# Reordering of the per-step schedule in the encoder tower across the tensor, scalar and vector engines

A Trainium2 kernel in raw Bass, reviewed for correctness before it was run.

## The reference

~~~python
import numpy as np
import jax
import jax.numpy as jnp
def _softmax(x, axis=-1):
    return jax.nn.softmax(x, axis=axis)
def _gelu(x):
    return jax.nn.gelu(x, approximate=True)
def _silu(x):
    return jax.nn.silu(x)
def _sigmoid(x):
    return jax.nn.sigmoid(x)
def _layernorm(x, axis=-1, eps=1e-05):
    m = jnp.mean(x, axis=axis, keepdims=True)
    v = jnp.var(x, axis=axis, keepdims=True)
    return (x - m) / jnp.sqrt(v + eps)
def _scatter_add(tgt, idx, src, axis=0):
    return tgt.at[idx].add(src)
def _segment_sum(src, seg, n):
    return jax.ops.segment_sum(src, seg, n)
kernel_name = 'mk_lm_tower_d1_tok_ids512_r4_702f9e'
def setup_inputs(seed: int=0):
    np.random.seed(seed)
    _w = jnp.asarray
    def _rec_inputs():
        import jax
        import jax.numpy as jnp
        _rk = jax.random.key(seed)
        x = jax.random.randint(jax.random.fold_in(_rk, 1), (4, 512), 0, 32, jnp.int32)
        fside_BS_event_times = 49.562 + 29.0317 * jax.random.normal(jax.random.fold_in(_rk, 21), (4, 512), jnp.float32)
        mask_BS_i1_0 = jnp.where(jnp.ones((4, 512), dtype=bool), 1, 0).astype(jnp.int32)
        return (x, fside_BS_event_times, mask_BS_i1_0)
    x, fside_BS_event_times, mask_BS_i1_0 = _rec_inputs()
    def _L0_tok_setup():
        import jax, jax.numpy as jnp
        import numpy as np
        EPS = 1e-05
        NEG_INF = -1000000000.0
        def _layernorm(x, g, b):
            mu = x.mean(-1, keepdims=True)
            var = x.var(-1, keepdims=True)
            return (x - mu) / jnp.sqrt(var + EPS) * g + b
        def _time_encoding(t, d_model):
            i = jnp.arange(d_model)
            div_term = jnp.exp((2.0 * (i // 2)).astype(jnp.float32) * (-np.log(10000.0) / d_model))
            phase = t[..., None] * div_term
            return jnp.where(i % 2 == 0, jnp.sin(phase), jnp.cos(phase))
        key = jax.random.key(seed)
        B, S, D, H, L, V, PAD = (16, 256, 128, 4, 4, 32, 0)
        ks = jax.random.split(key, 12)
        event_times = jax.random.uniform(ks[0], (B, S), dtype=jnp.float32) * 100.0
        event_types = jax.random.randint(ks[1], (B, S), 0, V)
        non_pad_mask = jnp.ones((B, S), dtype=jnp.int32)
        type_emb = (jax.random.normal(ks[2], (V, D), dtype=jnp.float32) * 0.02).at[PAD].set(0.0)
        def w(k):
            return jax.random.normal(k, (H, L, D, D), dtype=jnp.float32) / np.sqrt(D)
        Wq, Wk, Wv, Wo = (w(ks[3]), w(ks[4]), w(ks[5]), w(ks[6]))
        zb = jnp.zeros((H, L, D), dtype=jnp.float32)
        return dict(event_types=event_types, event_times=event_times, non_pad_mask=non_pad_mask, type_emb=type_emb, Wq=Wq, bq=zb, Wk=Wk, bk=zb, Wv=Wv, bv=zb, Wo=Wo, bo=zb, ln_scale=jnp.ones((H, L, D), dtype=jnp.float32), ln_bias=zb, final_scale=jnp.ones((D,), dtype=jnp.float32), final_bias=jnp.zeros((D,), dtype=jnp.float32))
    _L0_tok_all = _L0_tok_setup()
    _L0_tok_in = {k: v for k, v in _L0_tok_all.items() if k in ('type_emb', 'Wq', 'bq', 'Wk', 'bk', 'Wv', 'bv', 'Wo', 'bo', 'ln_scale', 'ln_bias', 'final_scale', 'final_bias')}
    del _L0_tok_all
    def _L0_attn_setup():
        import jax, jax.numpy as jnp
        import numpy as np
        key = jax.random.key(seed)
        x = jax.random.normal(key, (4, 1024, 128), dtype=jnp.float32)
        return {'x': x}
    _L0_attn_all = _L0_attn_setup()
    _L0_attn_in = {k: v for k, v in _L0_attn_all.items() if k in ()}
    del _L0_attn_all
    def _L0_ffn_setup():
        import jax, jax.numpy as jnp
        import numpy as np
        CAPACITY_FACTOR = 1.2
        key = jax.random.key(seed)
        k1, k2, k3 = jax.random.split(key, 3)
        B, S, D, E = (8, 1024, 128, 16)
        x = jax.random.normal(k1, (B, S, D), dtype=jnp.float32)
        switch_w = jax.random.normal(k2, (E, D), dtype=jnp.float32) * 0.02
        switch_b = jnp.zeros((E,), dtype=jnp.float32)
        expert_w = jax.random.normal(k3, (E, D, D), dtype=jnp.float32) * 0.02
        expert_b = jnp.zeros((E, D), dtype=jnp.float32)
        return {'x': x, 'switch_w': switch_w, 'switch_b': switch_b, 'expert_w': expert_w, 'expert_b': expert_b}
    _L0_ffn_all = _L0_ffn_setup()
    _L0_ffn_in = {k: v for k, v in _L0_ffn_all.items() if k in ('switch_w', 'switch_b', 'expert_w', 'expert_b')}
    del _L0_ffn_all
    return {'x': x, 'fside_BS_event_times': fside_BS_event_times, 'mask_BS_i1_0': mask_BS_i1_0, 'L0_tok_type_emb': _L0_tok_in['type_emb'], 'L0_tok_Wq': _L0_tok_in['Wq'], 'L0_tok_bq': _L0_tok_in['bq'], 'L0_tok_Wk': _L0_tok_in['Wk'], 'L0_tok_bk': _L0_tok_in['bk'], 'L0_tok_Wv': _L0_tok_in['Wv'], 'L0_tok_bv': _L0_tok_in['bv'], 'L0_tok_Wo': _L0_tok_in['Wo'], 'L0_tok_bo': _L0_tok_in['bo'], 'L0_tok_ln_scale': _L0_tok_in['ln_scale'], 'L0_tok_ln_bias': _L0_tok_in['ln_bias'], 'L0_tok_final_scale': _L0_tok_in['final_scale'], 'L0_tok_final_bias': _L0_tok_in['final_bias'], 'L0_ffn_switch_w': _L0_ffn_in['switch_w'], 'L0_ffn_switch_b': _L0_ffn_in['switch_b'], 'L0_ffn_expert_w': _L0_ffn_in['expert_w'], 'L0_ffn_expert_b': _L0_ffn_in['expert_b']}
def reference(x, fside_BS_event_times, mask_BS_i1_0, L0_tok_type_emb, L0_tok_Wq, L0_tok_bq, L0_tok_Wk, L0_tok_bk, L0_tok_Wv, L0_tok_bv, L0_tok_Wo, L0_tok_bo, L0_tok_ln_scale, L0_tok_ln_bias, L0_tok_final_scale, L0_tok_final_bias, L0_ffn_switch_w, L0_ffn_switch_b, L0_ffn_expert_w, L0_ffn_expert_b):
    import jax
    import jax.numpy as jnp
    def _L0_tok_ref(event_types, event_times, non_pad_mask, type_emb, Wq, bq, Wk, bk, Wv, bv, Wo, bo, ln_scale, ln_bias, final_scale, final_bias):
        import jax, jax.numpy as jnp
        import numpy as np
        EPS = 1e-05
        NEG_INF = -1000000000.0
        def _layernorm(x, g, b):
            mu = x.mean(-1, keepdims=True)
            var = x.var(-1, keepdims=True)
            return (x - mu) / jnp.sqrt(var + EPS) * g + b
        def _time_encoding(t, d_model):
            i = jnp.arange(d_model)
            div_term = jnp.exp((2.0 * (i // 2)).astype(jnp.float32) * (-np.log(10000.0) / d_model))
            phase = t[..., None] * div_term
            return jnp.where(i % 2 == 0, jnp.sin(phase), jnp.cos(phase))
        D = type_emb.shape[1]
        L = Wq.shape[1]
        enc_input = _time_encoding(event_times, D) + type_emb[event_types]
        mask3 = non_pad_mask[:, None, :]
        scale = 1.0 / np.sqrt(D)
        def run_head(hp):
            wq, bq_, wk, bk_, wv, bv_, wo, bo_, g, b = hp
            x = enc_input
            for l in range(L):
                xn = _layernorm(x, g[l], b[l])
                q = xn @ wq[l] + bq_[l]
                k = xn @ wk[l] + bk_[l]
                v = xn @ wv[l] + bv_[l]
                scores = jnp.einsum('bqd,bkd->bqk', q, k) * scale
                scores = jnp.where(mask3 == 0, NEG_INF, scores)
                a = jax.nn.softmax(scores, axis=-1)
                o = jnp.einsum('bqk,bkd->bqd', a, v) @ wo[l] + bo_[l]
                x = x + o
            return x
        heads = jax.vmap(run_head)((Wq, bq, Wk, bk, Wv, bv, Wo, bo, ln_scale, ln_bias))
        return _layernorm(heads.mean(0), final_scale, final_bias)
    def _L0_attn_ref(x):
        import jax, jax.numpy as jnp
        import numpy as np
        raw_weights = jnp.einsum('btk,bsk->bts', x, x)
        weights = jax.nn.softmax(raw_weights, axis=2)
        y = jnp.einsum('bts,bsk->btk', weights, x)
        return y
    def _L0_ffn_ref(x, switch_w, switch_b, expert_w, expert_b):
        import jax, jax.numpy as jnp
        import numpy as np
        CAPACITY_FACTOR = 1.2
        B, S, D = x.shape
        E = switch_w.shape[0]
        N = B * S
        xf = x.reshape(N, D)
        logits = xf @ switch_w.T + switch_b
        probs = jax.nn.softmax(logits, axis=-1)
        route_probs = jnp.max(probs, axis=-1)
        routes = jnp.argmax(probs, axis=-1)
        oh = jax.nn.one_hot(routes, E, dtype=jnp.int32)
        pos = jnp.take_along_axis(jnp.cumsum(oh, axis=0), routes[:, None], axis=1)[:, 0] - 1
        capacity = int(CAPACITY_FACTOR * N / E)
        keep = pos < capacity
        buf = jnp.zeros((E, capacity, D), dtype=xf.dtype).at[routes, pos].set(xf)
        y = jnp.einsum('ecd,efd->ecf', buf, expert_w) + expert_b[:, None, :]
        gathered = y[routes, jnp.minimum(pos, capacity - 1)]
        out = jnp.where(keep[:, None], gathered, xf) * route_probs[:, None]
        return out.reshape(B, S, D)
    h = _L0_tok_ref(x, fside_BS_event_times, mask_BS_i1_0, L0_tok_type_emb, L0_tok_Wq, L0_tok_bq, L0_tok_Wk, L0_tok_bk, L0_tok_Wv, L0_tok_bv, L0_tok_Wo, L0_tok_bo, L0_tok_ln_scale, L0_tok_ln_bias, L0_tok_final_scale, L0_tok_final_bias)
    h = h + _L0_attn_ref(_layernorm(h, axis=-1))
    h = h + _L0_ffn_ref(_layernorm(h, axis=-1), L0_ffn_switch_w, L0_ffn_switch_b, L0_ffn_expert_w, L0_ffn_expert_b)
    return h
_drawn_inputs = setup_inputs
def setup_inputs(seed=0):
    import zlib
    import numpy as np
    out = dict(_drawn_inputs(seed))
    spreads = {'L0_tok_bq': (0.0, 0.421),
     'L0_tok_bk': (0.0, 0.8),
     'L0_tok_bv': (0.0, 0.1),
     'L0_tok_bo': (0.0, 0.1),
     'L0_tok_ln_scale': (1.0, 0.2),
     'L0_tok_ln_bias': (0.0, 0.1),
     'L0_tok_final_scale': (1.0, 0.2),
     'L0_tok_final_bias': (0.0, 0.1),
     'L0_ffn_switch_b': (0.0, 0.367),
     'L0_ffn_expert_b': (0.0, 0.8)}
    factors = {'L0_tok_type_emb': 4.087, 'L0_ffn_switch_w': 3.946, 'L0_ffn_expert_w': 8.0}
    for name, (base, spread) in spreads.items():
        noise = np.random.default_rng([zlib.crc32(name.encode()), seed]).standard_normal(out[name].shape)
        drawn = base * np.exp(spread * noise) if base else spread * noise
        out[name] = jnp.asarray(drawn.astype(out[name].dtype))
    for name, factor in factors.items():
        out[name] = (out[name] * factor).astype(out[name].dtype)
    return out
~~~

## The kernel before

This version passed the check below.

Parts that the change does not touch are left out, as marked.

~~~python
from contextlib import ExitStack
import numpy as np
import concourse.bass as bass
from concourse import mybir
F32 = mybir.dt.float32
F32R = mybir.dt.float32r
BF16 = mybir.dt.bfloat16
I32 = mybir.dt.int32
U32 = mybir.dt.uint32
ALU = mybir.AluOpType
ACT = mybir.ActivationFunctionType
AX = mybir.AxisListType
P = 128
B, S = 4, 512
NC = S // P
NT = B * NC
H, L, V, E = 4, 4, 32, 16
NG = H * L
NU = NG * B
CAP = int(1.2 * B * S / E)
EPS = 1e-5
NEG = -1e9
SCALE = 1.0 / np.sqrt(P)
BIG = 1.5 * 2.0 ** 23
TWO_PI = 2.0 * np.pi
# ... lines 26 to 28 left out
PI_MAX = 3.1415925
NORMS = [(0, "heads"), (0, "y"), (1, "heads"), (1, "y"), (2, "heads"), (2, "y"), (3, "heads"), (0, "x3"),
         (3, "y"), (1, "x3"), (2, "x3"), (3, "x3")]
TURNS = [(0, "y"), (1, "y"), (2, "y"), (0, "x3"), (3, "y"), (1, "x3"), (2, "x3"), (3, "x3")]
ROW_BQ, ROW_BK, ROW_BV, ROW_LNB, ROW_LNS, ROW_EB, ROW_SW, ROW_END = 0, 16, 32, 48, 64, 80, 96, 112
C_ID, C_IOTA, C_DIV, C_FOLD, C_TRI, C_END = 0, 128, 145, 209, 337, 465
# ... lines 35 to 47 left out
def tower(nc, ids, times, mask, type_emb, Wq, bq, Wk, bk, Wv, bv, Wo, bo, ln_scale, ln_bias,
          final_scale, final_bias, switch_w, switch_b, expert_w, expert_b, const, out):
    with ExitStack() as ctx:
        def sb(name, shape, dt=F32):
            return ctx.enter_context(nc.sbuf_tensor(name, shape, dt))
        def sem(name):
            return ctx.enter_context(nc.semaphore(name))
        bank = [ctx.enter_context(nc.psum_tensor(f"bank{i}", [P, 512], F32)) for i in range(8)]
        SC = bank[0:2]
        SA = bank[2:4]
        TB = bank[4]
        XB = bank[5]
        OB = [t[:, 0:258].rearrange("p (c d) -> p c d", c=2) for t in bank[6:8]]
        EW = [XB, XB, bank[2], bank[3]]
        EMB = [bank[i] for i in (1, 2, 6, 7)]
        LOGIT = TB[:, 0:NC * E].rearrange("p (c e) -> p c e", e=E)
        CUM = TB[:, 0:NC * E].rearrange("p (c e) -> p c e", e=E)
        K = sb("K", [P, C_END])
# ... lines 66 to 78 left out
        masked_all = sb("masked_all", [P, B])
        some_key = sb("some_key", [P, B])
        key_bias = sb("key_bias", [P, NT])
        fin_s = sb("fin_s", [P, P])
# ... lines 83 to 92 left out
        X = sb("X", [P, H, B, S])
# ... lines 94 to 109 left out
        zl = [sb(f"zl{i}", [P, S], F32R) for i in range(4)]
        th = [sb(f"th{i}", [P, S], F32R) for i in range(2)]
        tl = [sb(f"tl{i}", [P, S], F32R) for i in range(2)]
        val = [sb(f"val{i}", [P, NC, P + 1]) for i in range(4)]
# ... lines 114 to 156 left out
        v_ready, v_copied, t_ready, th_ready = map(sem, "v_ready v_copied t_ready th_ready".split())
        sa_ready, max_ready, inj_ready, row_ready, tl_ready = map(
            sem, "sa_ready max_ready inj_ready row_ready tl_ready".split())
        sc_ready, exp_done, av_done, rsum_ready, x_updated = map(
            sem, "sc_ready exp_done av_done rsum_ready x_updated".split())
# ... lines 162 to 170 left out
        def unit(g, j, ahead):
            gg, b = g + (j + ahead) // B, (j + ahead) % B
            if isinstance(gg, int) and not 0 <= gg < NG:
                return None
            return gg, b, gg * B + b
        def next_pair(g):
            return None if isinstance(g, int) and g + 1 >= NG else g + 1
        def last_pair(g):
            return isinstance(g, int) and g == NG - 1
        def at_least(eng, s, n):
            if not isinstance(n, int) or n > 0:
                eng.wait_ge(s, n)
        def apart(eng, s, n):
            at_least(eng, s, n)
            if not isinstance(n, int):
                eng.sem_inc(passed, 1)
        def run_steps(step):
# ... lines 188 to 200 left out
        def _(sp):
# ... lines 202 to 209 left out
            def step(g, j):
                gw = next_pair(g)
                if j == 0 and gw is not None:
# ... lines 213 to 217 left out
                    sp.dma_start(bo_row[:, :], bo.rearrange("h l d -> (h l) d")[bass.ds(i, 1), :]).then_inc(ld_w, 16)
                if isinstance(g, int) and g == -1 and j == 0:
                    sp.dma_start(ew[:, :, :], expert_w.rearrange("e f d -> f e d")).then_inc(ld_tail, 16)
                    sp.dma_start(fin_s[:, :], final_scale.unsqueeze(0).to_broadcast([P, P])).then_inc(ld_tail, 16)
                    sp.dma_start(fin_b[:, :], final_bias.unsqueeze(0).to_broadcast([P, P])).then_inc(ld_tail, 16)
                if isinstance(g, int) and (g, j) in ((-1, 1), (-1, 2), (-1, 3), (0, 0)):
                    b = g * B + j + 3
                    sp.wait_ge(x_ready, b + 1)
# ... lines 226 to 233 left out
        def _(pe):
# ... lines 235 to 239 left out
            pe.wait_ge(rows_ready, 1)
            pe.transpose(TB[:, 0:ROW_END], rows[:, :], K[0:ROW_END, C_ID:C_ID + ROW_END]).then_inc(cols_turned, 1)
            pe.wait_ge(onehot_ready, 1)
            for b in range(B):
# ... lines 244 to 248 left out
            def scores(u, kc):
# ... lines 250 to 254 left out
                o = SC[kc % 2][:, :]
                pe.matmul(o, zh[b][:, ks], th[b % 2][:, :], start=True, stop=False)
                pe.matmul(o, zh[b][:, ks], tl[b % 2][:, :], start=False, stop=False)
                pe.matmul(o, zl[b][:, ks], th[b % 2][:, :], start=False, stop=True).then_inc(sc_ready, 1)
            def times_values(u, kc):
                g, b, n = u
                at_least(pe, exp_done, NC * n + kc + 1)
                if kc == 0:
                    at_least(pe, x_updated, n)
                    if isinstance(g, int) and n == 0:
                        pe.wait_ge(x_ready, B)
                for c in range(NC):
# ... lines 267 to 269 left out
                mm.then_inc(av_done, 1)
            def rough_scores(u, c):
                g, b, n = u
                if c == 0:
                    at_least(pe, th_ready, n + 1)
                    if isinstance(g, int) and n == 0:
                        pe.wait_ge(x_ready, 2)
                at_least(pe, max_ready, NC * n + c - 1)
                pe.matmul(SA[c % 2][:, :], th[b % 2][:, c * P:(c + 1) * P], zh[b][:, :],
                          start=True, stop=True).then_inc(sa_ready, 1)
            def turn_z(u):
                g, b, n = u
                at_least(pe, z_ready, n + 1)
                at_least(pe, v_copied, n)
                for c in range(NC):
                    mm = pe.transpose(XB[:, c * P:(c + 1) * P], z[b % 2][:, c, :], ident)
                mm.then_inc(zt_ready, 1)
            def values(u):
                g, b, n = u
                at_least(pe, zt_copied, n + 1)
                at_least(pe, w_ready, g + 1)
                for c in range(NC):
                    mm = pe.matmul(XB[:, c * P:(c + 1) * P], zT[b][:, c * P:(c + 1) * P], wvo[:, :],
                                   start=True, stop=True)
                mm.then_inc(v_ready, 1)
            def project(u):
                g, b, n = u
                at_least(pe, zlo_ready, n + 1)
                at_least(pe, tl_ready, n)
                pe.matmul(TB[:, :], g_hi[:, :], zh[b][:, :], start=True, stop=False)
                pe.matmul(TB[:, :], g_hi[:, :], zl[b][:, :], start=False, stop=False)
                pe.matmul(TB[:, :], g_lo[:, :], zh[b][:, :], start=False, stop=True).then_inc(t_ready, 1)
            def inject(u):
                g, b, n = u
                at_least(pe, max_ready, NC * (n + 1))
                for c in range(NC):
                    mm = pe.matmul(TB[0:1, c * P:(c + 1) * P], mcol[:, c:c + 1], negident[:, :],
                                   start=False, stop=True, skip_group_check=True)
                mm.then_inc(inj_ready, 1)
            def fold_1(gw, n2):
                at_least(pe, fold_ready, gw + 1)
                at_least(pe, ld_w, 80 * (gw + 1))
                if n2:
                    at_least(pe, zt_copied, n2[2] + 1)
                for k in range(3):
                    mm = pe.matmul(XB[:, k * P:(k + 1) * P], w_raw[:, k, :], fold_t[:, :], start=True, stop=True)
                mm.then_inc(w1_ready, 1)
            def fold_2(gw):
                at_least(pe, w_til_ready, gw + 1)
                at_least(pe, v_copied, gw * B - 1)
                pe.matmul(XB[:, 0:P], w_til[:, 0, :], w_til[:, 1, :], start=True, stop=True)
                pe.matmul(XB[:, P:2 * P], w_til[:, 2, :], w_raw[:, 3, :], start=True, stop=True).then_inc(w2_ready, 1)
            def turn_experts(q):
                pe.wait_ge(ew_folded, 4)
                if q == 1:
                    pe.wait_ge(ew_ready, 1)
                if q == 2:
                    pe.wait_ge(max_ready, NC * NU)
                for k in range(4):
                    mm = pe.transpose(EW[q][:, k * P:(k + 1) * P], ew[:, 4 * q + k, :], ident)
                mm.then_inc(ew_turned, 1)
            def step(g, j):
                last, now, nxt, nxt2 = (unit(g, j, a) for a in (-1, 0, 1, 2))
                gw = next_pair(g)
                if j == 2 and gw is not None: fold_2(gw)
                if now: scores(now, 0)
                if last: times_values(last, 2)
                if nxt: rough_scores(nxt, 0)
                if j == 2 and gw is not None:
                    at_least(pe, w_ready, gw + 1)
                if last_pair(g) and j >= 2: turn_experts(2 * j - 4)
                if nxt2: turn_z(nxt2)
                if nxt: rough_scores(nxt, 1)
                if last: times_values(last, 3)
                if nxt: rough_scores(nxt, 2)
                if nxt: rough_scores(nxt, 3)
                if now: scores(now, 1)
                if j == 1 and gw is not None:
                    at_least(pe, v_copied, gw * B - 1)
                    fold_1(gw, nxt2)
                if now: scores(now, 2)
                if nxt2:
                    if j == 1 and gw is not None:
                        at_least(pe, w1_copied, g + 2)
                    values(nxt2)
                if last_pair(g) and j >= 2: turn_experts(2 * j - 3)
                if nxt: inject(nxt)
                if now: scores(now, 3)
                if now: times_values(now, 0)
                if now: times_values(now, 1)
                if nxt2: project(nxt2)
            run_steps(step)(pe)
            def turn_rows(b, what):
                i = TURNS.index((b, what))
                if i == 0:
                    pe.wait_ge(ew_ready, 2)
                pe.wait_ge(*((y_ready, b + 1) if what == "y" else (x3_ready, b + 1)))
                if i:
                    pe.wait_ge(turned_copied, i)
                for c in range(NC):
                    mm = pe.transpose(XB[:, c * P:(c + 1) * P], val[b][:, c, 0:P] if what == "y" else x3[:, b * NC + c, :], ident)
                mm.then_inc(turned, 1)
            def tail_values(b, kc):
                pe.wait_ge(tail_exp, NC * b + kc + 1)
                if kc == 0:
                    pe.wait_ge(*((h1_ready, b) if b else (x_updated, NU)))
                for c in range(NC):
                    mm = pe.matmul(OB[c // 2][:, c % 2, :], prob[kc][:, c * P:(c + 1) * P], val[b][:, kc, :],
                                   start=(kc == 0 and c % 2 == 0), stop=(kc == NC - 1), skip_group_check=True)
                mm.then_inc(tail_av, 1)
            def tail_scores(b, kc):
                if kc == 0:
                    pe.wait_ge(turned_copied, TURNS.index((b, "y")) + 1)
                if NC * b + kc >= 2:
                    pe.wait_ge(tail_exp, NC * b + kc - 1)
                pe.matmul(SC[kc % 2][:, :], ones[:, :], square[:, b, :, :], start=True, stop=False)
                pe.matmul(SC[kc % 2][:, :], zT[b][:, kc * P:(kc + 1) * P], zT[b][:, :],
                          start=False, stop=True).then_inc(tail_sc, 1)
            def attend(b):
                tail_scores(b, 1)
                if b == 2: logits(0)
                tail_values(b, 0)
                tail_scores(b, 2)
                if b < B - 1: turn_rows(b + 1, "y")
                tail_values(b, 1)
                tail_scores(b, 3)
                if b == 3: logits(1)
                tail_values(b, 2)
                if b < B - 1: tail_scores(b + 1, 0)
                if b == B - 1: turn_groups(0)
                tail_values(b, 3)
            def logits(b):
                pe.wait_ge(turned_copied, TURNS.index((b, "x3")) + 1)
                if b:
                    pe.wait_ge(group_ready, b)
                for c in range(NC):
                    mm = pe.matmul(LOGIT[:, c, :], zT[b][:, c * P:(c + 1) * P], cols[:, ROW_SW:ROW_SW + E],
                                   start=True, stop=True)
                mm.then_inc(logit_ready, 1)
            def count_routes(b):
                pe.wait_ge(routed, b + 1)
                pe.matmul(CUM, tri[:, :], route1[:, b * NC:(b + 1) * NC, :], start=True, stop=True)
                for i in range((b + 1) * NC - 1):
                    c = max(i + 1 - b * NC, 0)
                    mm = pe.matmul(CUM[:, c:NC, :], ones[:, :], route1[:, i:i + 1, :].to_broadcast([P, NC - c, E]),
                                   start=False, stop=True, skip_group_check=True)
                mm.then_inc(cum_ready, 1)
            def turn_groups(j):
# ... lines 418 to 426 left out
            def experts(j):
# ... lines 428 to 433 left out
                for a in range(4):
                    js, es = slice(a * P, (a + 1) * P), slice(4 * a, 4 * a + 4)
                    pe.matmul(o, th[j % 2][:, js], eh[:, es, :], start=(a == 0), stop=False)
                    pe.matmul(o, th[j % 2][:, js], el[:, es, :], start=False, stop=False)
                    mm = pe.matmul(o, tl[j % 2][:, js], eh[:, es, :], start=False, stop=(a == 3))
                mm.then_inc(expert_out, 1)
# ... lines 440 to 445 left out
            turn_rows(1, "x3")
            count_routes(0)
            attend(3)
            turn_rows(2, "x3")
            count_routes(1)
            for j in range(NT):
                turn_groups(j + 1)
                experts(j)
                if j == 1: logits(2)
                if j == 3: turn_rows(3, "x3")
                if j == 4: count_routes(2)
                if j == 5: logits(3)
                if j == 7: count_routes(3)
        @block.scalar
        def _(act):
            act.dma_start(K[:, :], const).then_inc(ld_const, 16)
            act.dma_start(ids_b[:, :], ids.rearrange("b s -> (b s)").unsqueeze(0).to_broadcast([V, B * S])).then_inc(ld_ids, 16)
            act.dma_start(emb[:, :], type_emb).then_inc(ld_ids, 16)
            act.wait_ge(times_turned, 1)
            act.copy(time_cols[:, :], bank[0][:, 0:NT])
            act.copy(mask_cols[:, :], bank[0][:, NT:2 * NT]).then_inc(times_ready, 1)
            act.wait_ge(cols_turned, 1)
            act.copy(cols[:, 0:ROW_EB].rearrange("p (k l h) -> p k h l", l=L, h=H),
                     TB[:, 0:ROW_EB].rearrange("p (k h l) -> p k h l", l=L, h=H))
            act.copy(cols[:, ROW_EB:ROW_END], TB[:, ROW_EB:ROW_END]).then_inc(cols_ready, 1)
            def waves(b):
                act.wait_ge(angle_ready, b // 2 + 1)
                w = wave[:, b, :].rearrange("p (c i a) -> p c i a", c=NC, a=2)
                act.activation(w[:, :, :, 0], angle[:, b * NC:(b + 1) * NC, :], ACT.Sin)
                act.activation(w[:, :, :, 1], turns[:, b * NC:(b + 1) * NC, :], ACT.Sin, scale=-1.0, bias=half_pi[:, 0:1]).then_inc(wave_ready, 1)
            def exps(u, kc):
                g, b, n = u
                at_least(act, sc_ready, NC * n + kc + 1)
                at_least(act, av_done, NC * (n - 1) + kc + 1)
                act.activation(prob[kc][:, :], SC[kc % 2][:, :], ACT.Exp,
                               bias=key_bias[:, b * NC + kc:b * NC + kc + 1]).then_inc(exp_done, 1)
            def step(g, j):
                now, nxt, nxt2 = (unit(g, j, a) for a in (0, 1, 2))
                gw = next_pair(g)
                if isinstance(g, int) and (g, j) == (-1, 0):
                    waves(0)
                    waves(1)
                if isinstance(g, int) and (g, j) == (-1, 3):
                    waves(2)
                    waves(3)
                if j == 2 and gw is not None:
                    at_least(act, w2_ready, gw + 1)
                    act.activation(g_hi[:, :], XB[:, 0:P], ACT.Identity, scale=float(SCALE)).then_inc(w2_copied, 1)
                    act.copy(wvo[:, :], XB[:, P:2 * P]).then_inc(w2_copied, 1)
                if isinstance(g, int) and (g, j) == (0, 0):
                    act.wait_ge(mask_ready, 1)
                if now: exps(now, 0)
                if last_pair(g) and j >= 2: experts_high(2 * j - 4)
                if nxt2:
                    at_least(act, zt_ready, nxt2[2] + 1)
                    act.copy(zh[nxt2[1]][:, :], XB[:, :]).then_inc(zhi_ready, 1)
                    act.copy(zT[nxt2[1]][:, :], XB[:, :]).then_inc(zt_copied, 1)
                if now: exps(now, 1)
                if j == 1 and gw is not None:
                    at_least(act, w1_ready, gw + 1)
                    act.copy(w_til[:, :, :], XB[:, 0:3 * P].rearrange("p (k d) -> p k d", k=3)).then_inc(w1_copied, 1)
                if now: exps(now, 2)
                if last_pair(g) and j >= 2: experts_high(2 * j - 3)
                if nxt2:
                    at_least(act, v_ready, nxt2[2] + 1)
                    act.copy(val[nxt2[1]][:, :, 0:P], XB[:, :].rearrange("p (c d) -> p c d", c=NC)).then_inc(v_copied, 1)
                if nxt:
                    at_least(act, inj_ready, nxt[2] + 1)
                    act.activation(th[nxt[1] % 2][0:1, :], TB[0:1, :], ACT.Identity,
                                   scale=some_key[0:1, nxt[1]:nxt[1] + 1]).then_inc(row_ready, 1)
                if now: exps(now, 3)
                if nxt2:
                    if isinstance(g, int) and nxt2[2] == 0:
                        act.wait_ge(some_ready, 1)
                    at_least(act, t_ready, nxt2[2] + 1)
                    act.activation(th[nxt2[1] % 2][:, :], TB[:, :], ACT.Identity,
                                   scale=some_key[:, nxt2[1]:nxt2[1] + 1]).then_inc(th_ready, 1)
            def experts_high(q):
                act.wait_ge(ew_turned, q + 1)
                act.copy(eh[:, 4 * q:4 * q + 4, :], EW[q][:, :].rearrange("p (k d) -> p k d", k=4)).then_inc(ew_high, 1)
            run_steps(step)(act)
            def turned_copy(b, i):
                act.wait_ge(turned, i + 1)
                act.copy(zT[b][:, :], XB[:, :]).then_inc(turned_copied, 1)
            def attention_exps(b):
                for kc in range(NC):
                    act.wait_ge(tail_sc, NC * b + kc + 1)
                    if b:
                        act.wait_ge(tail_av, NC * (b - 1) + kc + 1)
                    act.activation(prob[kc][:, :], SC[kc % 2][:, :], ACT.Exp).then_inc(tail_exp, 1)
                    if b == B - 1 and kc == 1:
                        group_rows(0)
                    if kc == 2 and b < B - 1:
                        turned_copy(b + 1, TURNS.index((b + 1, "y")))
            def route_exps(b):
                js = slice(b * NC, (b + 1) * NC)
                act.wait_ge(lshift_ready, b + 1)
                act.activation(lexp[:, js, :], lexp[:, js, :], ACT.Exp).then_inc(lexp_ready, 1)
            def group_rows(j):
                if j < NT:
                    act.wait_ge(group_ready, j // NC + 1)
                    for a in range(4):
                        ins = act.activation(xg[j % 2][:, a, :], x3[:, j, :], ACT.Identity, scale=group[:, j, a:a + 1])
                    ins.then_inc(xg_ready, 1)
            def high_rows(j):
                act.wait_ge(grouped, j + 1)
                if j >= 2:
                    act.wait_ge(expert_out, j - 1)
                act.copy(th[j % 2][:, :], SA[j % 2][:, :]).then_inc(grouped_high, 1)
            turned_copy(0, 0)
            attention_exps(0)
            attention_exps(1)
            turned_copy(0, TURNS.index((0, "x3")))
            attention_exps(2)
            route_exps(0)
            turned_copy(1, TURNS.index((1, "x3")))
            attention_exps(3)
            high_rows(0)
            group_rows(1)
            route_exps(1)
            turned_copy(2, TURNS.index((2, "x3")))
            for j in range(NT):
                if j:
                    high_rows(j)
                group_rows(j + 2)
                if j == 3: route_exps(2)
                if j == 4: turned_copy(3, TURNS.index((3, "x3")))
                if j == 7: route_exps(3)
        @block.vector
        def _(dve):
            count = [0]
# ... lines 577 to 601 left out
            def encode(b):
# ... lines 603 to 612 left out
                dve.scalar_tensor_tensor(out=k, in0=a, scalar=-1.0, in1=a, op0=ALU.mult, op1=ALU.max).then_inc(angle_ready, 1)
            def some_keys():
                dve.wait_ge(key_mask_ready, 1)
                then(dve.tensor_reduce(masked_all[:, :], key_mask[:, :, :], AX.X, ALU.max))
                dve.tensor_scalar(some_key[:, :], masked_all[:, :], 0.0, None, ALU.is_equal).then_inc(some_ready, 1)
            def masks():
                dve.wait_ge(some_ready, 1)
                for b in range(B):
                    dve.tensor_scalar(key_mask[:, b, :], key_mask[:, b, :], some_key[:, b:b + 1], None, ALU.mult)
                dve.tensor_tensor(key_bias[:, :].rearrange("p (b c) -> p b c", b=B),
                                  mask_cols[:, :].rearrange("p (b c) -> p b c", b=B),
                                  some_key[:, :].unsqueeze(2).to_broadcast([P, B, NC]), ALU.mult).then_inc(mask_ready, 1)
            dve.wait_ge(times_ready, 1)
            encode(0)
            def maxima(u, c):
                g, b, n = u
                if c == 0:
                    apart(dve, inj_ready, n)
                apart(dve, sa_ready, NC * n + c + 1)
                sa = SA[c % 2][:, :]
                dve.tensor_tensor_reduce(out=sa, in0=sa, in1=key_mask[:, b, :], scale=1.0, scalar=-3e38,
                                         op0=ALU.add, op1=ALU.max, accum_out=mcol[:, c:c + 1]).then_inc(max_ready, 1)
            def row_stats(x, n, i):
                for c in range(NC):
                    ins = dve.bn_stats(stats[i][:, c, :], x[:, c * P:(c + 1) * P])
                ins.then_inc(stats_ready, 1)
                apart(dve, rstd_ready, n - 1)
                apart(dve, stats_ready, n + 1)
                for c in range(NC):
                    ins = dve.bn_aggr(mv[i][:, c, :], stats[i][:, c, :])
                ins.then_inc(mv_ready, 1)
            def step(g, j):
                last, now, nxt, nxt2, nxt3 = (unit(g, j, a) for a in (-1, 0, 1, 2, 3))
                gw = next_pair(g)
                if j == 2 and gw is not None:
                    at_least(dve, w2_copied, 2 * (gw + 1))
                    dve.scalar_tensor_tensor(out=g_lo[:, :], in0=XB[:, 0:P], scalar=float(SCALE), in1=g_hi[:, :].bitcast(F32),
                                             op0=ALU.mult, op1=ALU.subtract)
                    dve.tensor_tensor(wvo[0:1, :], wvo[0:1, :], bo_row[:, :], ALU.add).then_inc(w_ready, 1)
                if nxt3 and nxt3[2] is not None and isinstance(nxt3[0], int) and nxt3[0] == 0:
                    b = nxt3[1]
                    dve.wait_ge(wave_ready, b + 1)
                    dve.wait_ge(emb_ready, b + 1)
                    dve.tensor_tensor(X[:, 0, b, :], wave[:, b, :], EMB[b][:, :], ALU.add).then_inc(x_ready, 1)
                    dve.wait_ge(x_ready, b + 1)
                if isinstance(g, int) and g == 0 and j:
                    dve.wait_ge(x_copied[j - 1], 16)
                    if j == 3:
                        dve.wait_ge(x_copied[3], 16)
                if isinstance(g, int) and (g, j) == (-1, 3):
                    dve.wait_ge(mask_ready, 1)
                if nxt: maxima(nxt, 0)
                if last_pair(g) and j == 2: experts_low(0)
                if nxt: maxima(nxt, 1)
                if nxt: maxima(nxt, 2)
                if nxt: maxima(nxt, 3)
                if nxt2:
                    at_least(dve, zt_copied, nxt2[2] + 1)
                    dve.tensor_tensor(zl[nxt2[1]][:, :], zT[nxt2[1]][:, :], zh[nxt2[1]][:, :].bitcast(F32),
                                      ALU.subtract).then_inc(zlo_ready, 1)
                if last:
                    g_, b_, n_ = last
                    at_least(dve, av_done, NC * (n_ + 1))
                    dve.reciprocal(rsum[:, 0:2], OB[0][:, :, P])
                    dve.reciprocal(rsum[:, 2:4], OB[1][:, :, P]).then_inc(rsum_ready, 1)
                    at_least(dve, rsum_ready, n_ + 1)
                    if last_pair(g_):
                        dve.wait_ge(summed, (H - 1) * (b_ + 1))
                    for c in range(NC):
                        xs = h0[:, b_, c * P:(c + 1) * P] if last_pair(g_) else X[:, g_ % H, b_, c * P:(c + 1) * P]
                        ins = dve.scalar_tensor_tensor(out=xs, in0=OB[c // 2][:, c % 2, 0:P], scalar=rsum[:, c:c + 1],
                                                       in1=xs, op0=ALU.mult, op1=ALU.add)
                    ins.then_inc(x_updated, 1)
                if last_pair(g) and j == 2: experts_low(1)
                if nxt3:
                    row_stats(X[:, nxt3[0] % H, nxt3[1], :], nxt3[2], nxt3[1] % 2)
                if isinstance(g, int) and (g, j) == (-1, 1):
                    some_keys()
                if nxt:
                    at_least(dve, row_ready, nxt[2] + 1)
                    t = nxt[1] % 2
                    dve.scalar_tensor_tensor(out=tl[t][:, :], in0=TB[:, :], scalar=some_key[:, nxt[1]:nxt[1] + 1],
                                             in1=th[t][:, :].bitcast(F32), op0=ALU.mult, op1=ALU.subtract).then_inc(tl_ready, 1)
                if nxt3:
                    at_least(dve, rstd_ready, nxt3[2] + 1)
                    at_least(dve, zt_ready, nxt3[2] - 1)
                    for c in range(NC):
                        ins = dve.tensor_scalar(z[nxt3[1] % 2][:, c, 1:P], X[:, nxt3[0] % H, nxt3[1], c * P + 1:(c + 1) * P],
                                                mv[nxt3[1] % 2][:, c, 0:1], rstd[nxt3[1] % 2][:, c:c + 1],
                                                ALU.subtract, ALU.mult)
                    ins.then_inc(z_ready, 1)
                if isinstance(g, int) and (g, j) == (-1, 2):
                    encode(2)
                    masks()
                if last_pair(g) and j == 1:
                    heads_norm(0)
                if last_pair(g) and j == 2:
                    encoder_output(0)
                    heads_norm(1)
                if last_pair(g) and j == 3:
                    attention_input(0)
                    encoder_output(1)
                    heads_norm(2)
            def experts_low(q):
                dve.wait_ge(ew_high, q + 1)
                dve.tensor_tensor(el[:, 4 * q:4 * q + 4, :], EW[q][:, :].rearrange("p (k d) -> p k d", k=4),
                                  eh[:, 4 * q:4 * q + 4, :].bitcast(F32), ALU.subtract).then_inc(ew_ready, 1)
            def stats_of(b, what, x):
                i = NORMS.index((b, what))
                row_stats(x, NU + i, i % 2)
            def factors(b, what):
                i = NORMS.index((b, what))
                dve.wait_ge(rstd_ready, NU + i + 1)
                return mv[i % 2][:, :, 0], mv[i % 2][:, :, 1], rstd[i % 2]
            def normalised(out_, x, mean, factor, c):
                return dve.tensor_scalar(out_, x, mean[:, c:c + 1], factor[:, c:c + 1], ALU.subtract, ALU.mult)
            def heads_norm(b):
                dve.wait_ge(x_updated, NU - B + b + 1)
                stats_of(b, "heads", h0[:, b, :])
            def encoder_output(b):
                h3 = h0[:, b, :].rearrange("p (c d) -> p c d", c=NC)
                dve.wait_ge(ld_tail, 48)
                mean, _, factor = factors(b, "heads")
                for c in range(NC):
                    ins = normalised(h3[:, c, :], h3[:, c, :], mean, factor, c)
                then(ins)
                then(dve.tensor_tensor(h3, h3, fin_s[:, :].unsqueeze(1).to_broadcast([P, NC, P]), ALU.mult))
                then(dve.tensor_tensor(h3, h3, fin_b[:, :].unsqueeze(1).to_broadcast([P, NC, P]), ALU.add))
                stats_of(b, "y", h0[:, b, :])
            def attention_input(b):
                h3 = h0[:, b, :].rearrange("p (c d) -> p c d", c=NC)
                mean, variance, factor = factors(b, "y")
                then(dve.tensor_tensor(negsq[:, :], variance, factor[:, :], ALU.mult))
                then(dve.scalar_tensor_tensor(out=negsq[:, :], in0=negsq[:, :], scalar=-float(P), in1=factor[:, :],
                                              op0=ALU.mult, op1=ALU.mult))
                for c in range(NC):
                    normalised(val[b][:, c, 0:P], h3[:, c, :], mean, factor, c)
                dve.tensor_tensor(square[:, b, :, :], ident.unsqueeze(1).to_broadcast([P, NC, P]),
                                  negsq[:, :].unsqueeze(2).to_broadcast([P, NC, P]), ALU.mult).then_inc(y_ready, 1)
            run_steps(step)(dve)
            def attended(b):
                dve.wait_ge(tail_av, NC * (b + 1))
                dve.reciprocal(rsum[:, 0:2], OB[0][:, :, P])
                then(dve.reciprocal(rsum[:, 2:4], OB[1][:, :, P]))
                for c in range(NC):
# ... lines 758 to 804 left out
            def grouped_low(j):
                dve.wait_ge(grouped_high, j + 1)
                dve.tensor_tensor(tl[j % 2][:, :], SA[j % 2][:, :], th[j % 2][:, :].bitcast(F32),
                                  ALU.subtract).then_inc(grouped_ready, 1)
            def add_experts(j):
# ... lines 810 to 852 left out
        def _(pool):
# ... lines 854 to 873 left out
            def step(g, j):
                now, nxt2, nxt3 = (unit(g, j, a) for a in (0, 2, 3))
                gw = next_pair(g)
                if j == 0 and gw is not None:
# ... lines 878 to 884 left out
                if last_pair(g):
                    head_sums(j)
                if nxt3:
                    normaliser(nxt3[2], nxt3[1] % 2, eps_in)
                if isinstance(g, int) and g == 0:
                    q = slice(4 * j, 4 * j + 4)
                    if j == 0:
# ... lines 892 to 908 left out
_INS = ["x", "fside_BS_event_times", "mask_BS_i1_0", "L0_tok_type_emb", "L0_tok_Wq", "L0_tok_bq", "L0_tok_Wk",
# ... lines 910 to 912 left out
def kernel(**inputs):
# ... lines 914 to 917 left out
    for name in _INS:
        a = np.ascontiguousarray(inputs[name])
        arrays[f"in_{name}"] = a
        args.append(nc.dram_tensor(f"in_{name}", a.shape, mybir.dt.from_np(a.dtype), kind="ExternalInput").ap())
    const = shape_constants()
    arrays["in_const"] = const
    args.append(nc.dram_tensor("in_const", const.shape, F32, kind="ExternalInput").ap())
    args.append(nc.dram_tensor("out_h", (B, S, P), F32, kind="ExternalOutput").ap())
# ... lines 926 to 929 left out
~~~

## The change

The change shortens the path from the rough scores of the next unit to its corrected query rows. All four rough-score matmuls are issued earlier in the step. The max injection, the scalar engine's row copy and the vector engine's low-part subtraction then follow as soon as the maxima exist. Statistics for later units and the value copy, which are less urgent, move behind that chain, and the arithmetic stays the same.

~~~diff
--- before.py
+++ after.py
@@ -332,29 +332,29 @@
                 last, now, nxt, nxt2 = (unit(g, j, a) for a in (-1, 0, 1, 2))
                 gw = next_pair(g)
                 if j == 2 and gw is not None: fold_2(gw)
                 if now: scores(now, 0)
+                if nxt: rough_scores(nxt, 0)
                 if last: times_values(last, 2)
-                if nxt: rough_scores(nxt, 0)
+                if nxt: rough_scores(nxt, 1)
                 if j == 2 and gw is not None:
                     at_least(pe, w_ready, gw + 1)
                 if last_pair(g) and j >= 2: turn_experts(2 * j - 4)
                 if nxt2: turn_z(nxt2)
-                if nxt: rough_scores(nxt, 1)
-                if last: times_values(last, 3)
                 if nxt: rough_scores(nxt, 2)
                 if nxt: rough_scores(nxt, 3)
+                if last: times_values(last, 3)
                 if now: scores(now, 1)
                 if j == 1 and gw is not None:
                     at_least(pe, v_copied, gw * B - 1)
                     fold_1(gw, nxt2)
+                if nxt: inject(nxt)
                 if now: scores(now, 2)
                 if nxt2:
                     if j == 1 and gw is not None:
                         at_least(pe, w1_copied, g + 2)
                     values(nxt2)
                 if last_pair(g) and j >= 2: turn_experts(2 * j - 3)
-                if nxt: inject(nxt)
                 if now: scores(now, 3)
                 if now: times_values(now, 0)
                 if now: times_values(now, 1)
                 if nxt2: project(nxt2)
@@ -503,17 +503,17 @@
                 if now: exps(now, 1)
                 if j == 1 and gw is not None:
                     at_least(act, w1_ready, gw + 1)
                     act.copy(w_til[:, :, :], XB[:, 0:3 * P].rearrange("p (k d) -> p k d", k=3)).then_inc(w1_copied, 1)
+                if nxt:
+                    at_least(act, inj_ready, nxt[2] + 1)
+                    act.activation(th[nxt[1] % 2][0:1, :], TB[0:1, :], ACT.Identity,
+                                   scale=some_key[0:1, nxt[1]:nxt[1] + 1]).then_inc(row_ready, 1)
                 if now: exps(now, 2)
                 if last_pair(g) and j >= 2: experts_high(2 * j - 3)
                 if nxt2:
                     at_least(act, v_ready, nxt2[2] + 1)
                     act.copy(val[nxt2[1]][:, :, 0:P], XB[:, :].rearrange("p (c d) -> p c d", c=NC)).then_inc(v_copied, 1)
-                if nxt:
-                    at_least(act, inj_ready, nxt[2] + 1)
-                    act.activation(th[nxt[1] % 2][0:1, :], TB[0:1, :], ACT.Identity,
-                                   scale=some_key[0:1, nxt[1]:nxt[1] + 1]).then_inc(row_ready, 1)
                 if now: exps(now, 3)
                 if nxt2:
                     if isinstance(g, int) and nxt2[2] == 0:
                         act.wait_ge(some_ready, 1)
@@ -683,17 +683,17 @@
                         ins = dve.scalar_tensor_tensor(out=xs, in0=OB[c // 2][:, c % 2, 0:P], scalar=rsum[:, c:c + 1],
                                                        in1=xs, op0=ALU.mult, op1=ALU.add)
                     ins.then_inc(x_updated, 1)
                 if last_pair(g) and j == 2: experts_low(1)
-                if nxt3:
-                    row_stats(X[:, nxt3[0] % H, nxt3[1], :], nxt3[2], nxt3[1] % 2)
-                if isinstance(g, int) and (g, j) == (-1, 1):
-                    some_keys()
                 if nxt:
                     at_least(dve, row_ready, nxt[2] + 1)
                     t = nxt[1] % 2
                     dve.scalar_tensor_tensor(out=tl[t][:, :], in0=TB[:, :], scalar=some_key[:, nxt[1]:nxt[1] + 1],
                                              in1=th[t][:, :].bitcast(F32), op0=ALU.mult, op1=ALU.subtract).then_inc(tl_ready, 1)
+                if nxt3:
+                    row_stats(X[:, nxt3[0] % H, nxt3[1], :], nxt3[2], nxt3[1] % 2)
+                if isinstance(g, int) and (g, j) == (-1, 1):
+                    some_keys()
                 if nxt3:
                     at_least(dve, rstd_ready, nxt3[2] + 1)
                     at_least(dve, zt_ready, nxt3[2] - 1)
                     for c in range(NC):
~~~

## The check

The check is the build for the chip, then a run in the instruction-level simulator with its race detector on. The run must end, and the outputs must be finite and agree with the reference within bounds. The ways it can end:

A. it passes
B. a data race: two accesses to the same memory (SBUF, PSUM or DRAM) that nothing orders, a PSUM bank conflict among them
C. a semaphore race: a wait that different increments can meet, or an increment or clear that is not ordered with a wait and can change what the wait sees
D. deadlock or hang: instructions wait on each other for ever, whether the build finds the cycle, the simulator stops, or the run times out
E. NaN or inf turns up in an output or on the way
F. wrong values: finite, but they differ from the reference by more than the check allows
G. a read of memory that was never written or still holds another tile's data, or an access out of bounds
H. the build refuses the kernel: no space, an operand or instruction that the hardware rules do not allow, or a check of the builder such as low-precision accumulation
I. the chip stops the program with an error

## The review, before the run

Let n be the unit of step (g, j), so n = 4g + j, last = n-1, nxt = n+1, nxt2 = n+2.

**Rough scores and SA.** `rough_scores(nxt, c)` waits `max_ready >= 4(n+1)+c-1`.
- c=0 and c=1 need only unit n's maxima, from the previous step.
- c=2 and c=3 need this step's maxima 0 and 1, which need only rough scores 0 and 1.
- Banks 2 and 3 are therefore handed over in order.

**Deadlock.** `inject(nxt)` needs `max_ready` 4(n+2). All four rough scores precede it on PE, and nothing on DVE before the fourth maximum waits on a later PE instruction.
- ACT waits `inj_ready` after `exps(now, 1)`. PE reaches the inject without `exps(now, 2)`.
- In step (15, 2), `experts_low(0)` needs `turn_experts(0)`, which sits after rough 1 and, of the maxima, needs only unit 62's. `experts_low(1)` needs `turn_experts(1)`, after `scores(62, 2)`. No cycle.

**TB, th, tl, mcol.**
- The inject follows the `th` copy through `th_ready`, the rough scores and the maxima.
- The row copy into `th` row 0 follows `inj_ready`, so PE has finished the rough scores that read it.
- `tl` follows `row_ready`, and `project` waits `tl_ready`.
- `mcol` is protected by `apart(dve, inj_ready, n)`.

**DVE order.** `row_stats` and `some_keys` now follow `tl`. At (-1, 1) nxt is None, so `some_ready` still precedes its first use. The `z` step still waits `rstd_ready`. Increment counts per step are unchanged.

**XB (bank 5).** Within the steps, this bank is shared by `turn_z`, `fold_1`, `values`, `fold_2` and `turn_experts`.
- `turn_z(n+2)` waits `v_copied` n+2, which is exact.
- `fold_1` in step 4g+1 waits `gw * B - 1` = 4g+3. That covers unit 4g+2, copied in step 4g, so it is exact.
- `turn_experts(0)` has no `v_copied` wait. It follows `rough_scores(63, 0)`, whose `th_ready` 64 comes after the unit 63 value copy on ACT, so it is safe.
- `fold_2` runs first in step 4g+2 and also waits `at_least(pe, v_copied, gw * B - 1)`, which is 4g+3. The latest tenant of XB is `values` of unit 4g+3, issued in step 4g+1. Its ACT copy raises `v_copied` to 4g+4. The wait is one short and is already met by `fold_1`'s wait.

What else could order that copy before `fold_2`? Before the change, `project(4g+3)` at the end of step 4g+1 waited `tl_ready` 4g+3. That came from DVE after `row_ready` 4g+3, and ACT raised `row_ready` after `val[nxt2[1]]` had been copied from XB. The chain covered the copy by ACT program order.

After the change the row copy stands before `exps(now, 2)` and before the value copy, so the chain ends too early. The remaining PE waits after `values` do not help:
- `times_values(now, 0)` and `(now, 1)` reach only `exp_done` for `exps(now, 1)`, before the copy.
- `x_updated` and `zlo_ready` come from DVE work that does not depend on the value copy.
- `scores(now, 3)` has hidden waits, but `SC` reuse asks only for `exps(now, 1)`.
- `w_til_ready` is raised in hidden code. It presumably follows `w1_copied`, which ACT also raises before the value copy.

So PE may write `XB[:, 0:P]` and `XB[:, P:2 * P]` while ACT still reads `XB[:, :]` for unit 4g+3. The first case is g=0, j=2: the wait is for 3 and the needed value is 4. At g=-1 there is no value copy to collide with. The PSUM page of the Trainium skill says a TensorE write and a ScalarE access on the same bank and quadrant collide, so this is a bank conflict as well as an overwrite. In time the copy may usually win, which makes wrong values less likely than a race report.

**Numerics, shapes, dtypes.** All moved statements are textually identical.

**Least trusted place:** the `v_copied` wait in `fold_2`, now that `row_ready` no longer follows the value copy. The one escape is a hidden wait behind `w_til_ready`.

A 13%, B 77%, C 2%, D 3%, E 1%, F 2%, G 1%, H 0.5%, I 0.5%.

Forecast: B

## The result

The version failed with a data race.

~~~text
PsumBankConflict: PSUM bank conflict (core 0): PE WRITE(bank5) and the earlier Activation READ(bank5) both use PSUM bank 5, partitions 0-31, and nothing orders them: the earlier instruction is Activation instruction #44 and engine PE is only synchronized with Activation instructions through #42. Two engines may not access one 2048-byte PSUM bank within the same 32-partition quadrant at the same time, reads included and whether or not their bytes overlap (here partitions 0-127 on Activation and 0-127 on PE): the bank is one single-ported RAM per partition and the hardware does not arbitrate. On trn2 the NEFF runs to completion and NRT reports TRAINIUM_NC_ERROR_TYPE_PSUM_COLLISION (NRT_EXEC_COMPLETED_WITH_ERR, code 1004), a colliding read can return corrupted data and a colliding Activation or DVE write is mostly dropped; measured for every pairing of a PE write, an Activation read or write and a DVE read or write in one block, clean across quadrants and across banks. Order the two with a semaphore wait, or put them on different banks. (neuron-cc's scheduler fences such pairs, in a pass concourse does not run; Tile serializes the accesses to each PSUM bank.)
Prior Instruction I-1803 : ACT TensorCopy wait:S[v_ready]>=4 out=[dt.float32@val3_set:[[516, 128], [129, 4], [1, 128]]] in=[dt.float32@bank5_set:[[512, 128], [1, 512]]]  update:S[v_copied]++1
Current Instruction I-366 :  PE Matmult wait:S[v_copied]>=3 out=[dt.float32@bank5_set:[[512, 128], [1, 128]]] in=[dt.float32@w_til_set+128:[[384, 128], [1, 128]], dt.float32@w_til_set:[[384, 128], [1, 128]]] start_tensor_calc=True stop_tensor_calc=True tile_size=(128, 128) tile_position=(0, 0) 
~~~

## The repair

A later version passed the same check. Against the failing version:

~~~diff
--- before.py
+++ after.py
@@ -310,19 +310,19 @@
                 at_least(pe, fold_ready, gw + 1)
                 at_least(pe, ld_w, 80 * (gw + 1))
                 if n2:
                     at_least(pe, zt_copied, n2[2] + 1)
                 for k in range(3):
                     mm = pe.matmul(XB[:, k * P:(k + 1) * P], w_raw[:, k, :], fold_t[:, :], start=True, stop=True)
                 mm.then_inc(w1_ready, 1)
             def fold_2(gw):
                 at_least(pe, w_til_ready, gw + 1)
-                at_least(pe, v_copied, gw * B - 1)
+                at_least(pe, v_copied, gw * B)
                 pe.matmul(XB[:, 0:P], w_til[:, 0, :], w_til[:, 1, :], start=True, stop=True)
                 pe.matmul(XB[:, P:2 * P], w_til[:, 2, :], w_raw[:, 3, :], start=True, stop=True).then_inc(w2_ready, 1)
             def turn_experts(q):
                 pe.wait_ge(ew_folded, 4)
                 if q == 1:
                     pe.wait_ge(ew_ready, 1)
                 if q == 2:
                     pe.wait_ge(max_ready, NC * NU)
                 for k in range(4):
~~~

## Why

Bank 5 is `XB`. `values` writes a unit's value rows into it, and ACT copies them out with `act.copy(val[nxt2[1]][:, :, 0:P], XB[:, :]...)`, which raises `v_copied`. At j == 2, `fold_2` overwrites columns 0 to 255 of the same bank.

**The wait is one short.** `fold_2` waits `at_least(pe, v_copied, gw * B - 1)`. At g = 0, j = 2, `gw` is 1, so the wait asks for 3. The last tenant of `XB` is unit 3: step (0, 1) has `nxt2` = unit 3. Its copy waits `v_ready` 4 and raises `v_copied` from 3 to 4. The message shows this pair: an ACT copy with `wait:S[v_ready]>=4` into `val3`, and a PE Matmult with `wait:S[v_copied]>=3` that reads `w_til`.

**Why the passing version held.** In the old ACT order the row copy into `th[nxt[1] % 2][0:1, :]` stood after the value copy. In step (0, 1) it raises `row_ready` to 3. DVE's `tl` subtraction waits for that and raises `tl_ready` to 3, and `project` for unit 3 waits `at_least(pe, tl_ready, n)` with n = 3. `project` precedes `fold_2` on PE. PE therefore learned by this detour that the value copy was done.

**What the change did.** The ACT hunk puts the row copy before `exps(now, 2)` and the value copy. The detour still exists, but it now ends at an instruction two places before the copy. The message agrees: the copy is #44 and PE is synchronized only through #42. Counting the printed ACT instructions from one, with the three DMAs included and the steps begun at (-1, 0), gives row copy 42, `exps(now, 2)` 43 and value copy 44. The start of the numbering is not stated, so the absolute numbers are a fit. The distance of two follows from the code order.

**The other hunks.** By reading, the ACT move alone removes the order, since the row copy then precedes the value copy wherever PE issues `inject`. The PE reordering and the moved `row_stats` and `some_keys` on DVE did not cause the conflict. No partial version was run.

**The repair.** One line changes: the wait becomes `at_least(pe, v_copied, gw * B)`. At `gw` = 1 it asks for 4, the value that unit 3's copy raises. For any pair it asks for the copy of unit `gw * B - 1`, the last one issued before `fold_2`. At `gw` = 0 the old value was -1 and the new one is 0. `at_least` skips both, and no value copy has been issued yet.

This is a cure, because the write is now directly ordered after the read it would destroy. It cannot stall. In step 4g+1 PE issues `scores(now, 2)` and then `values`, both ahead of `fold_2`. What ACT waits for in that step up to the copy (`sc_ready`, `av_done`, `zt_ready`, `w1_ready`, `inj_ready`, `v_ready`) comes from PE instructions that also stand earlier. The repaired version keeps the new schedule on all three engines and passes.

**Not settled.** The run stops at the first conflict, so it does not show whether the overlap would have changed the values. The code that raises `w_til_ready` is left out. The message shows only that it gave PE no later knowledge of ACT than #42.

## On a chip

Yes, if the two instructions overlap in time: the PSUM page of the Trainium skill says that a TensorE write against a ScalarE read in one bank and quadrant raises a collision (status 1004) and can return wrong data to the reader. By the code, `fold_2` also overwrites columns 0 to 255 of the value rows that ACT is still copying. How often the timing would bring them together is not shown.

## The review in hindsight

The review named the fault, the lines and the first trip: "The wait is one short", with g=0, j=2, a wait for 3 and a needed value of 4. The message prints the wait for 3 and a copy that waits `v_ready` 4; by the code these belong to g=0, j=2 and to the copy that raises `v_copied` to 4.

The deciding step was to list the users of `XB` within the steps and compare the threshold of each `v_copied` wait with the latest value copy issued before it. `fold_1` and `turn_z` came out exact and `fold_2` did not. The review then asked "What else could order that copy before `fold_2`?", found the chain from `row_ready` through `tl_ready` to `project`, and saw that the ACT move cut it short.

It left one escape open, a hidden wait behind `w_til_ready`, and marked it as such. The message closes it: PE knew ACT only through #42. No real flaw shows in the reasoning.

## What to carry to other kernels

When an instruction is moved ahead of another on the same engine, list every wait elsewhere that is met by the moved instruction's semaphore, and ask which buffer it was also protecting through program order. For each writer of a shared PSUM bank, compare its own wait value with the count raised by the last reader. A wait that is one short can pass for as long as some other chain happens to cover the gap, so make the direct wait exact before reordering.
